# A change to a kernel

A Trainium2 kernel in Tile for eight cores. Each change is traced through the code before it is run; then its result is given, and at the end why.

## The inputs

From the reference program:

~~~python
kernel_name = 'mk_prb_d2_jaxref_r8_9c1601'
~~~

The reference program's inputs, by name, type and shape, before any split over the cores:

~~~text
L0_attn_hidden_states: bfloat16 [2, 1024, 256]
L0_attn_q_w: bfloat16 [256, 256]
L0_attn_q_b: bfloat16 [256]
L0_attn_k_w: bfloat16 [256, 256]
L0_attn_k_b: bfloat16 [256]
L0_attn_v_w: bfloat16 [256, 256]
L0_attn_v_b: bfloat16 [256]
L0_attn_o_w: bfloat16 [256, 256]
L0_attn_o_b: bfloat16 [256]
L0_ffn_W_up: bfloat16 [1024, 256]
L0_ffn_W_gate: bfloat16 [1024, 256]
L0_ffn_W_down: bfloat16 [256, 1024]
L1_attn_q_w: bfloat16 [256, 256]
L1_attn_k_w: bfloat16 [256, 256]
L1_attn_v_w: bfloat16 [256, 256]
L1_attn_q_b: bfloat16 [256]
L1_attn_k_b: bfloat16 [256]
L1_attn_v_b: bfloat16 [256]
L1_attn_out_w: bfloat16 [256, 256]
L1_attn_out_b: bfloat16 [256]
L1_ffn_SU_ug: bfloat16 [256]
L1_ffn_SU_dp: bfloat16 [1024]
L1_ffn_Wscale_ug: bfloat16 [2048]
L1_ffn_Wscale_dp: bfloat16 [256]
L1_ffn_W_up: bfloat16 [1024, 256]
L1_ffn_W_gate: bfloat16 [1024, 256]
L1_ffn_W_down: bfloat16 [256, 1024]
~~~

## The kernel

This version passes the check below. Lines that stand in the diff are not repeated here, as marked.

~~~python
import ml_dtypes
import numpy as np
from concourse import mybir
import concourse.bass as bass
AF = mybir.ActivationFunctionType
OP = mybir.AluOpType
AX = mybir.AxisListType
BF = mybir.dt.bfloat16
F32 = mybir.dt.float32
ALL = ("core_a", "core_b", "hbm")
GROUPS = [list(range(8))]
def input_shard_spec():
    spec = {"L0_attn_hidden_states": ("core_a", ("core_b", "hbm"), None)}
    for n in ("L0_attn_q_w", "L0_attn_k_w", "L0_attn_v_w", "L0_attn_o_w",
              "L1_attn_q_w", "L1_attn_k_w", "L1_attn_v_w", "L1_attn_out_w",
              "L0_ffn_W_up", "L0_ffn_W_gate",
              "L1_ffn_W_up", "L1_ffn_W_gate", "L1_ffn_W_down"):
        spec[n] = (ALL, None)
    spec["L0_ffn_W_down"] = (None, ALL)
    spec["L1_ffn_Wscale_dp"] = (ALL,)
    return spec
def _hadamard(n):
    h = np.ones((1, 1), np.float32)
    while h.shape[0] < n:
        h = np.block([[h, h], [h, -h]])
    return h.astype(np.float32)
def kernel(tc, ins, outs):
    nc = tc.nc
    V, S, G, PE, SP = nc.vector, nc.scalar, nc.gpsimd, nc.tensor, nc.sync
    out = outs[0]
    of = out[:, :, :].flatten_outer_dims()
    p = np.arange(128)
    h128 = _hadamard(128)
    eye = np.eye(128, dtype=np.float32)
    blk = (p[:, None] // 16 == p[None, :] // 16).astype(np.float32)
    cst_a = nc.inline_tensor(np.concatenate([eye, -eye], 1).astype(ml_dtypes.bfloat16), name="cst_a")
    cst_b = nc.inline_tensor(np.concatenate([blk, h128, -h128], 1).astype(ml_dtypes.bfloat16), name="cst_b")
    inv = 1.0 / 10000.0 ** (np.arange(0, 16, 2, dtype=np.float32) / 16)
    ang = np.arange(1024, dtype=np.float32)[None, :] * inv[p % 8][:, None].astype(np.float32)
    sgn = np.where(p % 16 < 8, -1.0, 1.0)[:, None]
    rope = np.zeros((128, 4, 2, 256), np.float32)
    rope[:, :, 0, :] = np.cos(ang).reshape(128, 4, 256)
    rope[:, :, 1, :] = (np.sin(ang) * sgn).reshape(128, 4, 256)
    rope_d = nc.inline_tensor(rope.transpose(1, 0, 2, 3).copy(), name="rope_tab")
    ET = mybir.EngineType
    with tc.sbuf_pool(name="sb", bufs=1) as sb, \
            tc.manual_schedule(engines={ET.PE, ET.Activation, ET.DVE, ET.Pool, ET.SP}):
        def T(shape, dt, name):
            return sb.tile(shape, dt, name=name)
        def mm(o, l, r, first, last=False):
# ... lines 51 to 58 stand in the diff
        cctx = tc.collective(replica_groups=GROUPS, shared_outs=[t[:] for t in gat.values()], sems=len(gat))
        cc = cctx.__enter__()
        gsem = dict(zip(gat, cc.sems))
        def bcast(n, src, pat="R p f -> S p R f"):
            cc.remote_dma_broadcast_einops(gat[n][:], src, remote_sem=gsem[n], repeat=pat)
            cc.wait_inc(gsem[n], 16, acquire=[gat[n][:]])
        u0 = T([128, 3, 256], BF, "u0")
        SP.dma_start(out=u0[:, 0, :], in_=ins["L0_ffn_W_up"][:, :])
        SP.dma_start(out=u0[:, 1, :], in_=ins["L0_ffn_W_gate"][:, :])
        SP.dma_start(out=u0[:, 2, :].rearrange("p (t e) -> p t e", t=2),
                     in_=ins["L0_ffn_W_down"][:, :].rearrange("(t p) e -> p t e", p=128))
        ca = T([128, 256], BF, "ca")
        SP.dma_start(out=ca[:], in_=cst_a[:, :])
        wn0 = T([128, 256], BF, "wn0")
# ... lines 73 to 79 stand in the diff
        rowb = T([128, 8, 256], BF, "rowb")
        V.memset(rowb[:], 0.0)
        rows = {}
        for i, n in enumerate(("L0_attn_k_b", "L0_attn_v_b", "L0_attn_q_b", "L0_attn_o_b", "L1_attn_k_b",
                               "L1_attn_v_b", "L1_attn_q_b", "L1_attn_out_b")):
            rows[n] = rowb[:, i, :]
        def row_dma(n):
            SP.dma_start(out=rows[n][0:1, :], in_=ins[n][:].unsqueeze(0))
        wn1 = T([128, 256], BF, "wn1")
        for i, n in enumerate(("q", "k", "v", "out")):
            SP.dma_start(out=wn1[32 * i:32 * i + 32, :], in_=ins[f"L1_attn_{n}_w"][:, :])
        for n in ("L0_attn_k_b", "L0_attn_v_b", "L0_attn_q_b"):
            row_dma(n)
        pid_g = G.partition_id()
        brA = T([12, 128], BF, "brA")
        wsc = ins["L1_ffn_Wscale_ug"][:].rearrange("(a r p) -> a r p", a=2, r=8)
        G.dma_start(out=brA[0:2, :].unsqueeze(1), in_=wsc[:, bass.ds(pid_g, 1), :])
        u1 = T([128, 2, 256], BF, "u1")
        SP.dma_start(out=cbm[:], in_=cst_b[:, :])
        SP.dma_start(out=brA[2:4, :], in_=ins["L1_ffn_SU_ug"][:].rearrange("(t p) -> t p", t=2))
        SP.dma_start(out=brA[4:12, :], in_=ins["L1_ffn_SU_dp"][:].rearrange("(t p) -> t p", t=8))
        SP.dma_start(out=u1[:, 0, :], in_=ins["L1_ffn_W_up"][:, :])
        SP.dma_start(out=u1[:, 1, :], in_=ins["L1_ffn_W_gate"][:, :])
        for n in ("L0_attn_o_b", "L1_attn_k_b", "L1_attn_q_b", "L1_attn_v_b"):
            row_dma(n)
        pid_sp = SP.partition_id()
        cs = T([128, 2, 256], F32, "cs")
        pos = SP.snap(pid_sp % 4)
        SP.dma_start(out=cs[:].unsqueeze(0).rearrange("a p b c -> p a b c"),
                     in_=rope_d[bass.ds(pos, 1), :, :, :].rearrange("a p b c -> p a b c"))
        d1 = T([32, 1024], BF, "d1")
        SP.dma_start(out=d1[:], in_=ins["L1_ffn_W_down"][:, :])
        dsc = T([32, 1], BF, "dsc")
        SP.dma_start(out=dsc[:], in_=ins["L1_ffn_Wscale_dp"][:].unsqueeze(1))
        row_dma("L1_attn_out_b")
        wrm = T([128, 512], BF, "wrm")
        V.memset(wrm[:], 0.0)
        ones = T([128, 256], BF, "ones")
        V.memset(ones[:], 0.0)
        V.memset(ones[0:1, :], 1.0)
        rsw = T([128, 2, 256], BF, "rsw")
        V.memset(rsw[:], 0.0)
        onesf = T([128, 128], F32, "onesf")
        V.memset(onesf[:], 1.0)
        pwr = T([128, 2], F32, "pwr")
        V.memset(pwr[:], -0.5)
        epsc = T([128, 1], F32, "epsc")
# ... lines 127 to 146 stand in the diff
        ajunk = T([128, 3, 256], BF, "ajunk")
        for i in range(3):
            S.activation(ajunk[:, i, :], u0[:, i, :], AF.Abs, accum_out=asum[:, i:i + 1])
        easum = gat["easum"]
        bcast("easum", asum[:])
        def ln_stats(src, tag):
            mv = T([128, 2, 2], F32, f"mv{tag}")
            ve = T([128, 2], F32, f"ve{tag}")
            rs = T([128, 2], F32, f"rs{tag}")
            for t in range(2):
                st = T([128, 6], F32, f"st{tag}{t}")
                V.bn_stats(out=st[:], in_=src[:, t, :])
                V.bn_aggr(out=mv[:, t, :], in_=st[:])
                V.tensor_scalar(ve[:, t:t + 1], mv[:, t, 1:2], 1e-5, None, OP.add)
                G.tensor_tensor(rs[:, t:t + 1], ve[:, t:t + 1], pwr[:, 0:1], OP.pow)
            return mv, rs
# ... lines 163 to 169 stand in the diff
                    PE.transpose(pt[kt][:, t, :], xn[:, t, 128 * kt:128 * kt + 128], ident)
            S.copy(xt[:, 0, :], fl(pt[0][:]))
# ... lines 172 to 179 stand in the diff
        S.copy(wt0[:], fl(pw0[:]))
        e0 = gat["e0"]
# ... lines 182 to 188 stand in the diff
        V.tensor_reduce(tsum[:], pas[:].rearrange("p (r c) -> p c r", c=3), AX.X, OP.add)
        scl = T([128, 3], F32, "scl")
        V.tensor_scalar(scl[:], tsum[:], 1.0 / 262144.0, 1e-8, OP.mult, OP.add)
        thr = T([128, 2, 3], F32, "thr")
        V.tensor_scalar(thr[:, 0, :], scl[:], 0.5, None, OP.mult)
# ... lines 194 to 217 stand in the diff
        S.copy(wt1[:, :, 0:128], pw1[:])
        wsrc = pw1[:, :, 0:64].rearrange("p k (g a d) -> p k g a d", a=2, d=8)
        wsv = wt1[:, :, 128:192].rearrange("p k (g a d) -> p k g a d", a=2, d=8)
# ... lines 221 to 230 stand in the diff
            mm(pk[t][:], ones[:, 0:128], rows["L0_attn_k_b"], True)
            for kt in range(2):
                mm(pk[t][:], xt0[:, kt, 128 * t:128 * t + 128], e0v[:, kt, 1, :], False, kt == 1)
            S.activation(mk[:, t, :], pk[t][:], AF.Relu, scale=-1.0)
            S.activation(mk[:, t, :], mk[:, t, :], AF.Exp, scale=-1.0)
            V.scalar_tensor_tensor(kp[:, t, :], pk[t][:], 0.0, mk[:, t, :], OP.max, OP.add)
        for t in range(2):
            mm(pv0[:, t, :], ones[:, 0:128], rows["L0_attn_v_b"], t == 0)
# ... lines 239 to 260 stand in the diff
        V.tensor_copy(kvs[:, :, 16:17], pc[:, :, 128:129])
# ... lines 262 to 287 stand in the diff
        kbd = T([128, 2, 136], BF, "kbd")
        maskv = mask.rearrange("p (h e) -> p h e", h=8)
        for m in range(2):
# ... lines 291 to 313 stand in the diff
        wt3 = T([128, 2, 2, 128], BF, "wt3")
        for k2 in range(2):
            S.activation(wt3[:, :, k2, :], ph1[:, :, k2, :], AF.Copy, scale=su_ug[:, k2:k2 + 1])
# ... lines 317 to 359 stand in the diff
        ek = [gat["ek0"], gat["ek1"]]
        ev = gat["ev"]
        def proj(pp, mi, n, m):
            bs = (rows[n], rsw[:, 1 - mi, :])
            for j, mm_ in enumerate((mi, mi + 4)):
                mm(pp[:, j, :], bs[j][:, 128 * m:128 * m + 128], ones[:, :], j == 0)
                for kt in range(2):
                    mm(pp[:, j, :], e1v[:, kt, mm_, 128 * m:128 * m + 128], xt1[:, kt, :], False, kt == 1)
        def ropes(dst, pp, m):
            ra = sb.tile([128, 2, 256], F32, name="ra", tag="ra", bufs=2)
# ... lines 370 to 385 stand in the diff
                mm(pv[:, t, :], xt1[:, kt, 128 * t:128 * t + 128], e1v[:, kt, 2, :], False, kt == 1)
        vn = T([128, 2, 256], BF, "vn")
# ... lines 388 to 396 stand in the diff
        h1 = T([128, 8, 256], BF, "h1")
# ... lines 398 to 406 stand in the diff
            S.activation(fl(th1[:, 2 * h:2 * h + 2, :]), fl(pf[:]), AF.Tanh, scale=0.5)
            pgs.append(pf)
        def ffn1_silu(h):
            V.scalar_tensor_tensor(fl(gt1[:, 2 * h:2 * h + 2, :]), fl(th1[:, 2 * h:2 * h + 2, :]), 1.0, fl(pgs[h][:]), OP.add, OP.mult)
        kb = [T([128, 4, 2, 128], BF, f"kb{m}") for m in range(2)]
        def kcopy(m):
            V.tensor_copy(kb[m][:].rearrange("p r t c -> p r (t c)"), ek[m][:, bass.ds(b4, 4), :])
        def vcopy():
# ... lines 415 to 465 stand in the diff
            V.tensor_copy(wa[:], ph2[:])
            src, dst = wa, wb
            for g in (1, 2, 4):
                sv = src[:].rearrange("p (a b c) -> p a b c", b=2, c=32 * g)
                dv = dst[:].rearrange("p (a b c) -> p a b c", b=2, c=32 * g)
                V.tensor_tensor(dv[:, :, 0, :], sv[:, :, 0, :], sv[:, :, 1, :], OP.add)
                V.tensor_tensor(dv[:, :, 1, :], sv[:, :, 0, :], sv[:, :, 1, :], OP.subtract)
                src, dst = dst, src
            wt4 = T([128, 8, 32], BF, "wt4")
            V.tensor_tensor(wt4[:], src[:].rearrange("p (t c) -> p t c", t=8),
                            su_dp.unsqueeze(2).to_broadcast([128, 8, 32]), OP.mult)
            bcast("e3b", fl(wt4[:]))
        e3b = gat["e3b"]
        e3bv = e3b[:].rearrange("p r (t c) -> p r t c", t=8)
# ... lines 480 to 486 stand in the diff
            f = i - 1
            for t in range(2):
                mm(y1[:, t, :], h1[:, f, 128 * t:128 * t + 128], e3bv[:, :, f, :], False)
# ... lines 490 to 496 stand in the diff
                mm(pq1[0][:, j, :], e1v[:, kt, 4 * j, 128:256], xt1[:, kt, :], False, kt == 1)
            if j == 1:
# ... lines 499 to 566 stand in the diff
~~~

## The check

Each version is built for the chip and then run in the instruction-level simulator with its race detector on. The run must end, and the outputs must be finite and agree with the reference within bounds. A version can fail by a data race, a semaphore race, a deadlock, NaN or inf, wrong values, a read of memory that it has not written, or a refusal by the build. The simulator fills memory that was never written with NaN and refuses most reads of bytes that still belong to an earlier tile. Tile gives a tile its slot at its first write; tiles of one tag take their slots in the order in which the code first writes them, while other ready work may be reordered; a deadlock over slots is found when the kernel is built.

## Change 1, to the kernel above

~~~diff
--- before.py
+++ after.py
@@ -51,8 +51,8 @@
             PE.matmul(o, lhsT=l, rhs=r, start=first, stop=last, skip_group_check=True)
         def fl(ap):
             return ap.rearrange("p a b -> p (a b)")
-        gshape = {"easum": [128, 8, 3], "e0": [128, 8, 8, 32], "e2a": [128, 8, 512], "ekv": [128, 8, 34],
-                  "e2b": [128, 8, 256], "e1": [128, 12, 8, 32], "e3a": [128, 8, 512], "ek0": [128, 8, 256],
+        gshape = {"easum": [128, 8, 3], "e0": [128, 8, 8, 32], "e2u": [128, 8, 256], "e2g": [128, 8, 256],
+                  "ekv": [128, 8, 34], "e2b": [128, 8, 256], "e1": [128, 12, 8, 32], "e3a": [128, 8, 512], "ek0": [128, 8, 256],
                   "ev": [128, 8, 512], "ek1": [128, 8, 256], "e3b": [128, 8, 256], "fin0": [128, 8, 256],
                   "fin1": [128, 8, 256]}
         gat = {n: T(sh, F32 if n in ("easum", "ekv") else BF, n) for n, sh in gshape.items()}
@@ -73,7 +73,7 @@
         x = T([128, 2, 256], BF, "x")
         SP.dma_start(out=x[:], in_=ins["L0_attn_hidden_states"][0, :, :].rearrange("(t p) d -> p t d", p=128))
         for i, n in enumerate(("q", "k", "v", "o")):
-            G.dma_start(out=wn0[32 * i:32 * i + 32, :], in_=ins[f"L0_attn_{n}_w"][:, :])
+            (SP, SP, G, G)[i].dma_start(out=wn0[32 * i:32 * i + 32, :], in_=ins[f"L0_attn_{n}_w"][:, :])
         cbm = T([128, 384], BF, "cbm")
         ident, nident = ca[:, 0:128], ca[:, 128:256]
         mask, had, nhad = cbm[:, 0:128], cbm[:, 128:256], cbm[:, 256:384]
@@ -127,20 +127,18 @@
         V.memset(epsc[:], 1e-6)
         va = T([128, 2, 2, 130], BF, "va")
         V.memset(va[:, :, :, 128:130], 1.0)
-        vb = T([128, 8, 16, 18], BF, "vb")
-        V.memset(vb[:, :, :, 16:18], 1.0)
         pid_v = V.partition_id()
         b4 = V.snap((pid_v // 4) * 4)
         dum = T([128, 1], F32, "dum")
         S.activation(dum[:], epsc[:], AF.Exp)
         psa = tc.psum_pool(name="psa", bufs=1)
         pa = psa.__enter__()
-        def PA(shape, dt, name):
-            return pa.tile(shape, dt, name=name, tag="A", bufs=4)
-        def PB(shape, dt, name):
-            return pa.tile(shape, dt, name=name, tag="B", bufs=4)
+        nps = [0]
+        def PS(bank, shape, dt, name):
+            nps[0] += 1
+            return pa.tile(shape, dt, name=name, tag=f"p{nps[0]}", bufs=1, offset=2048 * bank)
         def warm(n, cols=512):
-            w = PA([128, 512], F32, "w")
+            w = PS(7, [128, 512], F32, "w")
             for _ in range(n):
                 mm(w[:, 0:cols], wrm[:, 0:128], wrm[:, 0:cols], True, True)
         asum = T([128, 3], F32, "asum")
@@ -163,7 +161,7 @@
         def ln_apply(src, mv, rs, tag):
             xn = T([128, 2, 256], BF, f"xn{tag}")
             xt = T([128, 2, 256], BF, f"xt{tag}")
-            pt = [PA([128, 2, 128], BF, f"pt{tag}{kt}") for kt in range(2)]
+            pt = [PS((3, 4)[kt], [128, 2, 128], BF, f"pt{tag}{kt}") for kt in range(2)]
             for t in range(2):
                 V.tensor_scalar(xn[:, t, :], src[:, t, :], mv[:, t, 0:1], rs[:, t:t + 1], OP.subtract, OP.mult)
                 for kt in range(2):
@@ -172,8 +170,7 @@
             V.tensor_copy(xt[:, 1, :], fl(pt[1][:]))
             return xt
         warm(8)
-        y0 = PB([128, 2, 256], F32, "y0")
-        pw0 = PA([128, 2, 128], BF, "pw0")
+        pw0 = PS(0, [128, 2, 128], BF, "pw0")
         for kt in range(2):
             PE.transpose(pw0[:, kt, :], wn0[:, 128 * kt:128 * kt + 128], ident)
         wt0 = T([128, 256], BF, "wt0")
@@ -182,7 +179,7 @@
         bcast("e0", wt0[:].rearrange("p (a c) -> p a c", c=32), "R p a c -> S p a R c")
         e0v = e0[:].rearrange("p (k m) r c -> p k m (r c)", k=2)
         mv0, rs0 = ln_stats(x, "0")
-        pas = PA([128, 24], F32, "pas")
+        pas = PS(1, [128, 24], F32, "pas")
         mm(pas[:], onesf[:], fl(easum[:]), True, True)
         warm(5)
         tsum = T([128, 3], F32, "tsum")
@@ -194,24 +191,25 @@
         V.tensor_scalar(thr[:, 1, :], scl[:], -0.5, None, OP.mult)
         hs0 = thr[:, 0, 0:1]
         tq = T([128, 3, 2, 256], BF, "tq")
-        wt2 = T([128, 768], BF, "wt2")
-        pw2 = [PA([128, 4, 128], F32, "pw2a"), PA([128, 2, 128], F32, "pw2b")]
-        def quant(i):
+        wt2 = T([128, 3, 256], BF, "wt2")
+        def quant(i, bank):
             V.tensor_scalar(tq[:, i, 0, :], u0[:, i, :], thr[:, 0, i:i + 1], None, OP.is_gt)
             V.tensor_scalar(tq[:, i, 1, :], u0[:, i, :], thr[:, 1, i:i + 1], None, OP.is_lt)
+            pw2 = PS(bank, [128, 2, 128], F32, "pw2")
             for h in range(2):
-                o = pw2[i // 2][:, 2 * (i % 2) + h, :]
-                mm(o, tq[:, i, 0, 128 * h:128 * h + 128], ident, i in (0, 2) and h == 0)
-                mm(o, tq[:, i, 1, 128 * h:128 * h + 128], nident, False, True)
-        quant(0)
-        quant(1)
-        S.copy(wt2[:, 0:512], fl(pw2[0][:]))
-        e2a, e2b = gat["e2a"], gat["e2b"]
-        bcast("e2a", wt2[:, 0:512])
-        e2av = e2a[:].rearrange("p r (i k c) -> p r i k c", i=2, k=2)
+                mm(pw2[:, h, :], tq[:, i, 0, 128 * h:128 * h + 128], ident, h == 0)
+                mm(pw2[:, h, :], tq[:, i, 1, 128 * h:128 * h + 128], nident, False, True)
+            S.copy(wt2[:, i, :], fl(pw2[:]))
+            bcast(("e2u", "e2g", "e2b")[i], wt2[:, i, :])
+        quant(0, 2)
         xt0 = ln_apply(x, mv0, rs0, "0")
-        warm(4)
-        pw1 = PA([128, 2, 128], BF, "pw1")
+        quant(1, 5)
+        e2 = [gat["e2u"][:].rearrange("p r (k c) -> p r k c", k=2), gat["e2g"][:].rearrange("p r (k c) -> p r k c", k=2)]
+        e2b = gat["e2b"]
+        vb = T([128, 8, 16, 32], BF, "vb")
+        V.memset(vb[:, :, :, 16:32], 0.0)
+        V.memset(vb[:, :, :, 16:17], 1.0)
+        pw1 = PS(0, [128, 2, 128], BF, "pw1")
         for kt in range(2):
             PE.transpose(pw1[:, kt, :], wn1[:, 128 * kt:128 * kt + 128], ident)
         wt1 = T([128, 2, 192], BF, "wt1")
@@ -221,10 +219,28 @@
         for a in range(2):
             S.copy(wsv[:, :, :, a, :], wsrc[:, :, :, 1 - a, :])
         e1 = gat["e1"]
-        bcast("e1", wt1[:].rearrange("p a (m c) -> p (a m) c", c=32), "R p a c -> S p a R c")
         e1v = e1[:].rearrange("p (k m) r c -> p k m (r c)", k=2)
-        pk = [PA([128, 256], F32, f"pk{t}") for t in range(2)]
-        pv0 = PB([128, 2, 256], F32, "pv0")
+        warm(2)
+        h0 = T([128, 8, 256], BF, "h0")
+        th = T([128, 4, 512], BF, "th")
+        ta = T([128, 4, 512], BF, "ta")
+        gg = T([128, 4, 512], BF, "gg")
+        def ffn0_mm(i, fp, bank):
+            pf = PS(bank, [128, 2, 256], F32, "pf")
+            for f in range(2):
+                for kt in range(2):
+                    mm(pf[:, f, :], e2[i][:, 2 * fp + f, kt, :], xt0[:, kt, :], kt == 0 and f == 0, kt == 1)
+            return pf
+        def ffn0_up(fp, bank):
+            pf = ffn0_mm(0, fp, bank)
+            S.activation(th[:, fp, :], fl(pf[:]), AF.Tanh, scale=hs0)
+            V.scalar_tensor_tensor(ta[:, fp, :], th[:, fp, :], 1.0, fl(pf[:]), OP.add, OP.mult)
+        def ffn0_gate(fp, bank, eng):
+            pf = ffn0_mm(1, fp, bank)
+            S.activation(gg[:, fp, :], fl(pf[:]), AF.Copy, scale=cprod[:])
+            eng.tensor_tensor(fl(h0[:, 2 * fp:2 * fp + 2, :]), ta[:, fp, :], gg[:, fp, :], OP.mult)
+        pk = [PS((1, 5)[t], [128, 256], F32, f"pk{t}") for t in range(2)]
+        pv0 = PS(3, [128, 2, 256], F32, "pv0")
         mk = T([128, 2, 256], F32, "mk")
         kp = T([128, 2, 256], BF, "kp")
         for t in range(2):
@@ -239,22 +255,11 @@
             for kt in range(2):
                 mm(pv0[:, t, :], xt0[:, kt, 128 * t:128 * t + 128], e0v[:, kt, 2, :], False, kt == 1)
         S.copy(va[:, :, :, 0:128], pv0[:].rearrange("p t (m c) -> p t m c", m=2))
-        pq = PB([128, 2, 256], F32, "pq")
-        for m in range(2):
-            mm(pq[:, m, :], rows["L0_attn_q_b"][:, 128 * m:128 * m + 128], ones[:, :], m == 0)
-            for kt in range(2):
-                mm(pq[:, m, :], e0v[:, kt, 0, 128 * m:128 * m + 128], xt0[:, kt, :], False, kt == 1)
-        quant(2)
-        S.copy(wt2[:, 512:768], fl(pw2[1][:]))
-        mq = T([128, 2, 256], F32, "mq")
-        qp = T([128, 2, 256], BF, "qp")
-        S.activation(mq[:], pq[:], AF.Relu, scale=-1.0)
-        S.activation(mq[:], mq[:], AF.Exp, scale=-1.0)
-        pc = PB([128, 2, 130], F32, "pc")
+        ffn0_up(0, 2)
+        pc = PS(1, [128, 2, 130], F32, "pc")
         for t in range(2):
             for m in range(2):
                 mm(pc[:, m, :], kp[:, t, 128 * m:128 * m + 128], va[:, t, m, :], m == 0 and t == 0, t == 1)
-        warm(6)
         kvm = T([128, 2, 128], F32, "kvm")
         V.tensor_tensor(kvm[:], pc[:, :, 0:128], mask.unsqueeze(1).to_broadcast([128, 2, 128]), OP.mult)
         kvs = T([128, 2, 17], F32, "kvs")
@@ -262,26 +267,23 @@
         V.tensor_reduce(kvs[:, :, 0:16], kvm[:].rearrange("p m (h e) -> p m e h", h=8), AX.X, OP.add)
         ekv = gat["ekv"]
         bcast("ekv", fl(kvs[:]))
-        V.scalar_tensor_tensor(fl(qp[:]), fl(pq[:]), 0.0, fl(mq[:]), OP.max, OP.add)
-        bcast("e2b", wt2[:, 512:768])
+        ffn0_up(1, 0)
         cprod = T([128, 1], F32, "cprod")
         V.tensor_scalar(cprod[:], scl[:, 0:1], scl[:, 1:2], scl[:, 2:3], OP.mult, OP.mult)
         V.tensor_scalar(cprod[:], cprod[:], 0.5, None, OP.mult)
-        h0 = T([128, 8, 256], BF, "h0")
-        def ffn0(fp):
-            pf = [PA([128, 2, 256], F32, f"pf{i}") for i in range(2)]
-            for i in range(2):
-                for f in range(2):
-                    for kt in range(2):
-                        mm(pf[i][:, f, :], e2av[:, 2 * fp + f, i, kt, :], xt0[:, kt, :], kt == 0 and f == 0, kt == 1)
-            th = sb.tile([128, 512], BF, name="th", tag="th", bufs=2)
-            gg = sb.tile([128, 512], BF, name="gg", tag="gg", bufs=2)
-            ta = sb.tile([128, 512], BF, name="ta", tag="ta", bufs=2)
-            S.activation(th[:], fl(pf[0][:]), AF.Tanh, scale=hs0)
-            S.activation(gg[:], fl(pf[1][:]), AF.Copy, scale=cprod[:])
-            V.scalar_tensor_tensor(ta[:], th[:], 1.0, fl(pf[0][:]), OP.add, OP.mult)
-            V.tensor_tensor(fl(h0[:, 2 * fp:2 * fp + 2, :]), ta[:], gg[:], OP.mult)
-        ffn0(0)
+        pq = PS(4, [128, 2, 256], F32, "pq")
+        for m in range(2):
+            mm(pq[:, m, :], rows["L0_attn_q_b"][:, 128 * m:128 * m + 128], ones[:, :], m == 0)
+            for kt in range(2):
+                mm(pq[:, m, :], e0v[:, kt, 0, 128 * m:128 * m + 128], xt0[:, kt, :], False, kt == 1)
+        mq = T([128, 2, 256], F32, "mq")
+        qp = T([128, 2, 256], BF, "qp")
+        S.activation(mq[:], pq[:], AF.Relu, scale=-1.0)
+        S.activation(mq[:], mq[:], AF.Exp, scale=-1.0)
+        V.scalar_tensor_tensor(fl(qp[:]), fl(pq[:]), 0.0, fl(mq[:]), OP.max, OP.add)
+        ffn0_up(2, 5)
+        quant(2, 7)
+        bcast("e1", wt1[:].rearrange("p a (m c) -> p (a m) c", c=32), "R p a c -> S p a R c")
         kvt = T([128, 34], F32, "kvt")
         V.tensor_reduce(kvt[:], ekv[:, bass.ds(b4, 4), :].rearrange("p r f -> p f r"), AX.X, OP.add)
         kvtv = kvt[:].rearrange("p (m f) -> p m f", m=2)
@@ -291,23 +293,71 @@
             V.tensor_scalar(kbd[:, m, 128:136], maskv[:, :, 0], kvtv[:, m, 16:17], None, OP.mult)
             V.tensor_tensor(kbd[:, m, 0:128].rearrange("p (h e) -> p h e", h=8), maskv,
                             kvtv[:, m, 0:16].unsqueeze(1).to_broadcast([128, 8, 16]), OP.mult)
-        pcb = PA([128, 12], BF, "pcb")
+        ffn0_gate(0, 2, G)
+        ffn0_up(3, 3)
+        an = T([128, 2, 256], BF, "an")
+        rz0 = T([128, 2, 2, 8], F32, "rz0")
+        pn = []
+        for t in range(2):
+            pn.append(PS((1, 4)[t], [128, 2, 136], F32, f"pn{t}"))
+            for m in range(2):
+                mm(pn[t][:, m, :], qp[:, m, 128 * t:128 * t + 128], kbd[:, m, :], m == 0, True)
+        ffn0_gate(1, 0, G)
+        for t in range(2):
+            V.tensor_scalar(rz0[:, t, :, :], pn[t][:, :, 128:136], 1e-6, None, OP.add)
+        for t in range(2):
+            V.reciprocal(rz0[:, t, :, :], rz0[:, t, :, :])
+        for t in range(2):
+            for m in range(2):
+                V.tensor_tensor(an[:, t, 128 * m:128 * m + 128].rearrange("p (h e) -> p h e", h=8),
+                                pn[t][:, m, 0:128].rearrange("p (h e) -> p h e", h=8),
+                                rz0[:, t, m, :].unsqueeze(2).to_broadcast([128, 8, 16]), OP.mult)
+        ffn0_gate(2, 2, V)
+        y0 = PS(6, [128, 2, 256], F32, "y0")
+        for t in range(2):
+            mm(y0[:, t, :], ones[:, 0:128], rows["L0_attn_o_b"], t == 0)
+            mm(y0[:, t, :], ident, x[:, t, :], False)
+        pat = PS(1, [128, 2, 256], BF, "pat")
+        for t in range(2):
+            for m in range(2):
+                PE.transpose(pat[:, m, 128 * t:128 * t + 128], an[:, t, 128 * m:128 * m + 128], ident)
+        ffn0_gate(3, 5, V)
+        at0 = T([128, 2, 256], BF, "at0")
+        S.copy(at0[:], pat[:])
+        for f in range(4):
+            for t in range(2):
+                mm(y0[:, t, :], h0[:, f, 128 * t:128 * t + 128], e2b[:, f, :], False)
+        for t in range(2):
+            for m in range(2):
+                mm(y0[:, t, :], at0[:, m, 128 * t:128 * t + 128], e0v[:, m, 3, :], False)
+        for f in range(4, 8):
+            for t in range(2):
+                mm(y0[:, t, :], h0[:, f, 128 * t:128 * t + 128], e2b[:, f, :], False, f == 7)
+        pcb = PS(7, [128, 12], BF, "pcb")
         PE.transpose(pcb[:], brA[:], ident[0:12, 0:12])
         cb = T([128, 12], F32, "cb")
         S.copy(cb[:], pcb[:])
         su_ug, su_dp = cb[:, 2:4], cb[:, 4:12]
         du = T([128, 2, 128], BF, "du")
         for i in range(2):
-            V.tensor_scalar(du[:, i, :], ident, cb[:, i:i + 1], (1.0 / 32.0, 1.0 / 16.0)[i], OP.mult, OP.mult)
-        pu1 = PA([128, 4, 128], F32, "pu1")
+            G.tensor_scalar(du[:, i, :], ident, cb[:, i:i + 1], (1.0 / 32.0, 1.0 / 16.0)[i], OP.mult, OP.mult)
+        for i, n in enumerate(("L1_attn_k_b", "L1_attn_q_b")):
+            for a in range(2):
+                G.tensor_copy(rsw[0:1, i, :].rearrange("p (g a d) -> p g a d", a=2, d=8)[:, :, a, :],
+                              rows[n][0:1, :].rearrange("p (g a d) -> p g a d", a=2, d=8)[:, :, 1 - a, :])
+        par = T([128, 2], F32, "par")
+        pm = mask.rearrange("p (a b) -> p a b", b=32)
+        mv1, rs1 = ln_stats(y0, "1")
+        for e in range(2):
+            V.tensor_reduce(par[:, e:e + 1], pm[:, :, 16 * e:16 * e + 1].rearrange("p a b -> p (a b)"), AX.X, OP.max)
+        pu1 = PS(0, [128, 4, 128], F32, "pu1")
         for i in range(2):
             for kt in range(2):
                 mm(pu1[:, 2 * i + kt, :], u1[:, i, 128 * kt:128 * kt + 128], du[:, i, :], i == 0 and kt == 0, True)
         ut = T([128, 4, 128], BF, "ut")
         S.copy(ut[:], pu1[:])
         utv = ut[:].rearrange("p (i k) c -> p i k c", i=2)
-        ffn0(1)
-        ph1 = PB([128, 2, 2, 128], F32, "ph1")
+        ph1 = PS(2, [128, 2, 2, 128], F32, "ph1")
         for k2 in range(2):
             for kt in range(2):
                 mm(ph1[:, :, k2, :], nhad if (k2 == 1 and kt == 1) else had, utv[:, :, kt, :], k2 == 0 and kt == 0, kt == 1)
@@ -317,43 +367,8 @@
         e3a = gat["e3a"]
         e3av = e3a[:].rearrange("p r (i k c) -> p r i k c", i=2, k=2)
         bcast("e3a", wt3[:].rearrange("p a b c -> p (a b c)"))
-        an = T([128, 2, 256], BF, "an")
-        rz0 = T([128, 2, 2, 8], F32, "rz0")
-        pn = []
-        for t in range(2):
-            pn.append(PB([128, 2, 136], F32, f"pn{t}"))
-            for m in range(2):
-                mm(pn[t][:, m, :], qp[:, m, 128 * t:128 * t + 128], kbd[:, m, :], m == 0, True)
-        for t in range(2):
-            V.tensor_scalar(rz0[:, t, :, :], pn[t][:, :, 128:136], 1e-6, None, OP.add)
-            V.reciprocal(rz0[:, t, :, :], rz0[:, t, :, :])
-        for t in range(2):
-            for m in range(2):
-                V.tensor_tensor(an[:, t, 128 * m:128 * m + 128].rearrange("p (h e) -> p h e", h=8),
-                                pn[t][:, m, 0:128].rearrange("p (h e) -> p h e", h=8),
-                                rz0[:, t, m, :].unsqueeze(2).to_broadcast([128, 8, 16]), OP.mult)
-        ffn0(2)
-        pat = PB([128, 2, 256], BF, "pat")
-        for t in range(2):
-            for m in range(2):
-                PE.transpose(pat[:, m, 128 * t:128 * t + 128], an[:, t, 128 * m:128 * m + 128], ident)
-        at0 = T([128, 2, 256], BF, "at0")
-        S.copy(at0[:], pat[:])
-        ffn0(3)
-        for t in range(2):
-            mm(y0[:, t, :], ones[:, 0:128], rows["L0_attn_o_b"], t == 0)
-            mm(y0[:, t, :], ident, x[:, t, :], False)
-            for m in range(2):
-                mm(y0[:, t, :], at0[:, m, 128 * t:128 * t + 128], e0v[:, m, 3, :], False)
-        for i, n in enumerate(("L1_attn_k_b", "L1_attn_q_b")):
-            for a in range(2):
-                G.tensor_copy(rsw[0:1, i, :].rearrange("p (g a d) -> p g a d", a=2, d=8)[:, :, a, :],
-                              rows[n][0:1, :].rearrange("p (g a d) -> p g a d", a=2, d=8)[:, :, 1 - a, :])
-        for f in range(8):
-            for t in range(2):
-                mm(y0[:, t, :], h0[:, f, 128 * t:128 * t + 128], e2b[:, f, :], False, f == 7)
-        warm(10)
-        mv1, rs1 = ln_stats(y0, "1")
+        x1 = T([128, 2, 256], F32, "x1")
+        warm(4)
         xt1 = ln_apply(y0, mv1, rs1, "1")
         kT = T([128, 2, 256], BF, "kT")
         qT = T([128, 2, 256], BF, "qT")
@@ -370,16 +385,15 @@
             V.tensor_tensor(ra[:], pp[:], cs[:], OP.mult)
             V.tensor_tensor(dst[:, m, :], ra[:, 0, :], ra[:, 1, :], OP.add)
         qm = T([128, 2, 2, 2, 128], BF, "qm")
-        par = T([128, 2], F32, "par")
-        pm = mask.rearrange("p (a b) -> p a b", b=32)
         def qmask(m):
             for e in range(2):
                 V.tensor_scalar(qm[:, m, :, e, :], qT[:, m, :].rearrange("p (t c) -> p t c", t=2), par[:, e:e + 1], None, OP.mult)
-        pk0 = PA([128, 2, 256], F32, "pk0")
+        S.copy(x1[:], y0[:])
+        pk0 = PS(0, [128, 2, 256], F32, "pk0")
         proj(pk0, 1, "L1_attn_k_b", 0)
         ropes(kT, pk0, 0)
         bcast("ek0", kT[:, 0, :])
-        pv = PB([128, 2, 256], F32, "pv")
+        pv = PS(1, [128, 2, 256], F32, "pv")
         for t in range(2):
             mm(pv[:, t, :], ones[:, 0:128], rows["L1_attn_v_b"], t == 0)
             for kt in range(2):
@@ -388,9 +402,7 @@
         S.copy(vn[:], pv[:])
         ev = gat["ev"]
         bcast("ev", fl(vn[:]))
-        for e in range(2):
-            V.tensor_reduce(par[:, e:e + 1], pm[:, :, 16 * e:16 * e + 1].rearrange("p a b -> p (a b)"), AX.X, OP.max)
-        pq0 = PA([128, 2, 256], F32, "pq0")
+        pq0 = PS(2, [128, 2, 256], F32, "pq0")
         proj(pq0, 0, "L1_attn_q_b", 0)
         ropes(qT, pq0, 0)
         qmask(0)
@@ -398,9 +410,8 @@
         th1 = T([128, 8, 256], BF, "th1")
         gt1 = T([128, 8, 256], BF, "gt1")
         pgs = []
-        x1 = T([128, 2, 256], F32, "x1")
-        def ffn1_gate(h, pool):
-            pf = pool([128, 2, 256], F32, "pg")
+        def ffn1_gate(h, bank):
+            pf = PS(bank, [128, 2, 256], F32, "pg")
             for f in range(2):
                 for kt in range(2):
                     mm(pf[:, f, :], e3av[:, 2 * h + f, 1, kt, :], xt1[:, kt, :], kt == 0 and f == 0, kt == 1)
@@ -415,51 +426,39 @@
             for t in range(2):
                 V.tensor_copy(vb[:].rearrange("p (r t) h c -> p r t h c", t=2)[:, :, t, :, 0:16],
                               ev[:, bass.ds(b4, 4), 256 * t:256 * t + 256].rearrange("p r (h c) -> p r h c", h=16))
-        ffn1_gate(0, PA)
-        ffn1_gate(1, PA)
+        ffn1_gate(0, 3)
+        ffn1_gate(1, 6)
         ffn1_silu(0)
         kcopy(0)
         ffn1_silu(1)
-        pk1 = PB([128, 2, 256], F32, "pk1")
+        pk1 = PS(4, [128, 2, 256], F32, "pk1")
         proj(pk1, 1, "L1_attn_k_b", 1)
-        ffn1_gate(2, PB)
-        ffn1_gate(3, PB)
-        V.tensor_copy(x1[:], y0[:])
+        ffn1_gate(2, 5)
+        ffn1_gate(3, 7)
         ropes(kT, pk1, 1)
         bcast("ek1", kT[:, 1, :])
-        ffn1_silu(2)
-        ffn1_silu(3)
-        vcopy()
-        psa.__exit__(None, None, None)
-        psb = tc.psum_pool(name="psb", bufs=1)
-        ps = psb.__enter__()
-        def PS_S(shape, dt, name):
-            return ps.tile(shape, dt, name=name, tag="S", bufs=2)
-        def PS_O(shape, dt, name):
-            return ps.tile(shape, dt, name=name, tag="O", bufs=2)
-        def PS_M(shape, dt, name):
-            return ps.tile(shape, dt, name=name, tag="M", bufs=1)
         y1 = None
         pus = [None] * 4
         def ffn1_up(f):
             h = f // 2
             if f % 2 == 0:
-                pus[h] = PS_M([128, 2, 256], F32, "pu")
+                pus[h] = PS(7, [128, 2, 256], F32, "pu")
             for kt in range(2):
                 mm(pus[h][:, f % 2, :], e3av[:, f, 0, kt, :], xt1[:, kt, :], kt == 0 and f % 2 == 0, kt == 1)
             if f % 2 == 1:
                 V.tensor_tensor(h1[:, 2 * h:2 * h + 2, :], gt1[:, 2 * h:2 * h + 2, :], pus[h][:], OP.mult)
+        dt_ = T([128, 256], BF, "dt_")
         def down_weights():
             dscf = T([32, 1], F32, "dscf")
             V.tensor_scalar(dscf[:], dsc[:], 1.0 / 32.0, None, OP.mult)
             d1s = T([32, 1024], BF, "d1s")
             V.tensor_scalar(d1s[:], d1[:], dscf[:], None, OP.mult)
-            pd1 = PS_M([128, 8, 32], BF, "pd1")
+            pd1 = PS(7, [128, 8, 32], BF, "pd1")
             for t in range(8):
                 PE.transpose(pd1[:, t, :], d1s[:, 128 * t:128 * t + 128], ident[0:32, 0:32])
-            dt_ = T([128, 256], BF, "dt_")
             V.tensor_copy(dt_[:], fl(pd1[:]))
-            ph2 = PS_M([128, 256], F32, "ph2")
+        def down_hadamard():
+            ph2 = PS(7, [128, 256], F32, "ph2")
             mm(ph2[:], had, dt_[:], True, True)
             wa = T([128, 256], F32, "wa")
             wb = T([128, 256], F32, "wb")
@@ -480,7 +479,7 @@
         def ffn1_down(i):
             nonlocal y1
             if i == 0:
-                y1 = ps.tile([128, 2, 256], F32, name="y1", tag="Y", bufs=1)
+                y1 = PS(6, [128, 2, 256], F32, "y1")
                 for t in range(2):
                     mm(y1[:, t, :], ones[:, 0:128], rows["L1_attn_out_b"], t == 0)
                 return
@@ -490,7 +489,7 @@
         pq1 = [None]
         def q1(j):
             if j == 0:
-                pq1[0] = PS_M([128, 2, 256], F32, "pq1")
+                pq1[0] = PS(7, [128, 2, 256], F32, "pq1")
             bs = (rows["L1_attn_q_b"], rsw[:, 1, :])
             mm(pq1[0][:, j, :], bs[j][:, 128:256], ones[:, :], j == 0)
             for kt in range(2):
@@ -499,68 +498,86 @@
                 ropes(qT, pq1[0], 1)
                 qmask(1)
                 kcopy(1)
-        side = {1: lambda: q1(0), 2: lambda: q1(1)}
-        for f in range(8):
-            side[4 + f] = lambda f=f: ffn1_up(f)
-        side[12] = down_weights
-        for i in range(9):
-            side[20 + i] = lambda i=i: ffn1_down(i)
         fin = [gat["fin0"], gat["fin1"]]
-        def scores(qt, m, jp, kp2):
-            s = PS_S([128, 2, 2, 256], F32, "s")
+        chunks = [(qt, m, jp, kp2) for qt in range(2) for m in range(2) for jp in range(2) for kp2 in range(4)]
+        prs = [None] * 32
+        po = {}
+        def scores(ci):
+            qt, m, jp, kp2 = chunks[ci]
+            s = PS(2 * (ci % 2), [128, 2, 2, 256], F32, "s")
             for kt in range(2):
                 for j in range(2):
                     r0 = 32 * (2 * jp + j)
                     mm(s[:, j, kt, :], kb[m][r0:r0 + 32, kp2, kt, :],
                        qm[r0:r0 + 32, m, qt, :, :].rearrange("p a b -> p (a b)"), kt == 0, True)
-            pr = sb.tile([128, 2, 2, 2, 128], BF, name="pr", tag="pr", bufs=6)
-            S.activation(pr[:].rearrange("p a b c d -> p (a b c d)"),
+            prs[ci] = sb.tile([128, 2, 2, 2, 128], BF, name="pr", tag="pr", bufs=7)
+            S.activation(prs[ci][:].rearrange("p a b c d -> p (a b c d)"),
                          s[:].rearrange("p a b c -> p (a b c)"), AF.Exp, scale=0.25)
-            return pr
-        def values(po, pr, m, jp, kp2, first):
-            for j in range(2):
-                for e in range(2):
-                    hd = 8 * m + 2 * (2 * jp + j) + e
-                    for kt in range(2):
-                        mm(po[:, hd, :], pr[:, j, kt, e, :], vb[:, 2 * kp2 + kt, hd, 0:17], first, kp2 == 3 and kt == 1)
-                        first = False
-        def finish(qt, po):
-            rz = T([128, 16], F32, f"rz{qt}")
-            V.reciprocal(rz[:], po[:, :, 16])
-            on = T([128, 16, 16], BF, f"on{qt}")
-            V.tensor_tensor(on[:], po[:, :, 0:16], rz[:].unsqueeze(2).to_broadcast([128, 16, 16]), OP.mult)
-            pot = PS_M([128, 2, 128], BF, f"pot")
-            onf = fl(on[:])
-            for m in range(2):
-                PE.transpose(pot[:, m, :], onf[:, 128 * m:128 * m + 128], ident)
-            ot = T([128, 2, 128], BF, f"ot{qt}")
-            V.tensor_copy(ot[:], pot[:])
-            for m in range(2):
-                mm(y1[:, qt, :], ot[:, m, :], e1v[:, m, 3, :], False, m == 1)
+        def values(ci):
+            qt, m, jp, kp2 = chunks[ci]
+            if jp == 0 and kp2 == 0:
+                po[qt, m] = PS(4 + m, [128, 2, 128], F32, "po")
+            for kt in range(2):
+                for j in range(2):
+                    for e in range(2):
+                        c = 2 * j + e
+                        mm(po[qt, m][32 * c:32 * c + 32, jp, :], vb[:, 2 * kp2 + kt, 8 * m + 4 * jp + c, :],
+                           prs[ci][:, j, kt, e, :], jp == 0 and kp2 == 0 and kt == 0, kp2 == 3 and kt == 1)
+        ost = {}
+        def norm_a(qt, m):
+            o = T([128, 2, 128], BF, f"oT{qt}{m}")
+            (S.copy if qt == 1 and m == 1 else V.tensor_copy)(o[:], po[qt, m][:])
+            ost[qt, m] = o
+        def norm_b(qt, m):
+            pt = PS(4 + m, [128, 2, 4, 32], BF, "pto")
+            for g in range(2):
+                PE.transpose(pt[:, g, :, :].rearrange("p a b -> p (a b)"), ost[qt, m][:, g, :], ident)
+            rz = T([128, 2, 4], F32, f"rz{qt}{m}")
+            V.reciprocal(rz[:], pt[:, :, :, 16])
+            on = T([128, 2, 4, 16], BF, f"on{qt}{m}")
+            V.tensor_tensor(on[:], pt[:, :, :, 0:16], rz[:].unsqueeze(3).to_broadcast([128, 2, 4, 16]), OP.mult)
+            ost[qt, m] = on
+        def norm_c(qt, m):
+            pt = PS(4 + m, [128, 128], BF, "ptc")
+            PE.transpose(pt[:], ost[qt, m][:].rearrange("p a b c -> p (a b c)"), ident)
+            ot = T([128, 128], BF, f"ot{qt}{m}")
+            V.tensor_copy(ot[:], pt[:])
+            ost[qt, m] = ot
+        def norm_d(qt, m):
+            mm(y1[:, qt, :], ost[qt, m][:], e1v[:, m, 3, :], False, m == 1)
+        def store(qt):
             res = T([128, 256], BF, f"res{qt}")
             V.tensor_tensor(res[:], y1[:, qt, :], x1[:, qt, :], OP.add)
             bcast(f"fin{qt}", res[:])
             SP.dma_start(out=of.rearrange("(r t p) d -> t p r d", t=2, p=128)[qt], in_=fin[qt][:])
-        chunks = [(qt, m, jp, kp2) for qt in range(2) for m in range(2) for jp in range(2) for kp2 in range(4)]
-        pos_ = [None, None]
-        prs = []
-        LAG = 3
-        def late(i):
-            qt, m, jp, kp2 = chunks[i]
-            first = pos_[qt] is None
-            if first:
-                pos_[qt] = PS_O([128, 16, 17], F32, "po")
-            values(pos_[qt], prs[i], m, jp, kp2, first)
-        for ci, c in enumerate(chunks):
-            prs.append(scores(*c))
+        side = {i: [] for i in range(32)}
+        side[1] += [lambda: q1(0), lambda: ffn1_silu(2)]
+        side[2] += [lambda: q1(1), lambda: ffn1_silu(3)]
+        for f in range(8):
+            side[4 + f].append(lambda f=f: ffn1_up(f))
+        side[13].append(down_weights)
+        side[14].append(down_hadamard)
+        for i in range(9):
+            side[18 + i].append(lambda i=i: ffn1_down(i))
+        LAG = 4
+        for k, (qt, m) in enumerate(((0, 0), (0, 1), (1, 0))):
+            c0 = 8 * k + 7 + LAG
+            for d, fn in ((0, norm_a), (1, norm_b), (2, norm_c)):
+                side[c0 + d].append(lambda fn=fn, qt=qt, m=m: fn(qt, m))
+        side[27] += [lambda: norm_d(0, 0), lambda: norm_d(0, 1), lambda: store(0)]
+        side[29].append(lambda: norm_d(1, 0))
+        for ci in range(32):
+            scores(ci)
+            if ci == 3:
+                vcopy()
             if ci >= LAG:
-                late(ci - LAG)
-            if ci in side:
-                side[ci]()
-            if ci == 28:
-                finish(0, pos_[0])
-        for i in range(LAG):
-            late(32 - LAG + i)
-        finish(1, pos_[1])
-        psb.__exit__(None, None, None)
+                values(ci - LAG)
+            for fn in side[ci]:
+                fn()
+        for ci in range(32 - LAG, 32):
+            values(ci)
+        for fn in (norm_a, norm_b, norm_c, norm_d):
+            fn(1, 1)
+        store(1)
+        psa.__exit__(None, None, None)
         cctx.__exit__(None, None, None)
~~~

### Trace

1. The diff, hunk by hunk.
- `gshape`: `e2a` [128,8,512] becomes `e2u` and `e2g`, each [128,8,256]. `sems=len(gat)` grows by one.
- The `wn0` loads: q and k move from the G queue to the SP queue.
- PSUM: tags A and B (4 slots each) are replaced by `PS(bank, ...)`, with a fresh tag per tile, `bufs=1` and `offset=2048 * bank`. Pool `psb` disappears and one pool lives to the end.
- `quant(i, bank)` now makes its own `pw2`, copies it and broadcasts it.
- `vb` becomes [128,8,16,32], with a zero and one fill moved later.
- Layer 0 FFN is split into `ffn0_up` and `ffn0_gate`, with `th`, `ta`, `gg` as [128,4,512]. Two products go to G.
- Layer 0 attention, `y0`, `du`, `rsw`, `par` and `x1` are reordered. `du` moves to G and the `x1` copy to S.
- Layer 1: fixed banks, `ffn1_silu(2)` and `(3)` move into `side`, `down_weights` is split in two, `values` produces a transposed output, and `norm_a` to `norm_d` and `store` are new.

2. Names and sizes of the gathers. `e2[i][:, 2 * fp + f, kt, :]` views 256 columns as (k c) with c=128, giving [128,128], the shape `lhsT` needs. `quant(i)` broadcasts `wt2[:, i, :]`, [128,256], ordered h then column, so k=h. `gsem` is built from `zip(gat, cc.sems)`, so each gather keeps its own semaphore. Closed by those lines.

3. `quant` accumulation. h=0 starts the bank, then `nident` adds. h=1 lacks first, but its columns 128..255 had their bits cleared by the h=0 start, so it overwrites and then adds. The Trainium skill's PSUM page gives exactly this rule. Closed.

4. Operands on G. `eng.tensor_tensor(..., ta, gg, OP.mult)` touches only SBUF. `G.tensor_scalar(du..., ident, cb...)` reads SBUF, with `cb` copied from `pcb` by S. The `rsw` copies are SBUF. No PSUM operand reaches G here. `cprod` is written before `ffn0_gate(0, 2, G)`.

5. Space. `th`, `ta`, `gg` total 12288 bytes against 6144 before. `vb` is 8192 against 4608 and `pr` adds one slot of 2048. The gathers come to about 60 KiB; with the other tiles the total stays below 208 KiB.

6. Banks in layer 0, by code order. Bank 0: `pw0`, `pw1`, up(1), gate(1), `pu1`. Bank 1: `pas`, `pk0` of layer 0, `pc`, `pn0`, `pat`. Bank 2: `pw2`, up(0), gate(0), gate(2), `ph1`. Bank 3: `pt`, `pv0`, up(3), `pt`. Bank 4: `pt`, `pq`, `pn1`, `pt`. Bank 5: `pw2`, `pk1`, up(2), gate(3). Bank 6: `y0`. Bank 7: `w`, `pw2`, `pcb`, `w`. Does any tile have a reader coded after the next tile's first write? `pn[0]` is last read by the `an` products, coded before `pat`. `pq` is last read by the `qp` line, before `pn1`. Each of the others is also consumed before its successor. Closed.

7. Can bank 6 be reused by `ffn1_gate(1, 6)`? `y0` is last read by `S.copy(x1[:], y0[:])`, coded before `pk0`. Closed.

8. Banks entering the score loop. `pgs[0]` is bank 3, `pgs[1]` bank 6, `pgs[2]` bank 5, `pgs[3]` bank 7. `ffn1_silu(0)` and `(1)` come straight after their gates. `scores(0)` takes banks 0 and 1 (4096 bytes) and `scores(1)` takes 2 and 3. `pk0`, `pv`, `pq0` and `pgs[0]` have all been read by then. Closed for banks 0 to 3.

9. Bank 7 in the same stretch. Is `pgs[3]` read before another tile is written at bank 7? The lines are `side[1] += [lambda: q1(0), lambda: ffn1_silu(2)]` and `side[2] += [lambda: q1(1), lambda: ffn1_silu(3)]`. At ci=1, `q1(0)` runs `pq1[0] = PS(7, ...)` and its first matmul writes `pq1[0][:, 0, :]` at offset 14336. The only remaining reader of `pgs[3]`, `fl(pgs[h][:])` in `ffn1_silu(3)`, is coded at ci=2, after `q1(1)`. So bank 7 is asked for while `pgs[3]` is live.

10. What that overlap does. The gate tile can be released only after all its accessors, `ffn1_silu(3)` on V among them. PE at `q1(0)` therefore waits for V to run `ffn1_silu(3)`. V's coded order after `ffn1_silu(2)` is: `ropes(qT, pq1[0], 1)`, `qmask(1)`, `kcopy(1)`, then `ffn1_silu(3)`. `ropes` reads `pq1`, both halves, which PE has not written. `tc.manual_schedule` names PE, Activation, DVE, Pool and SP, so V keeps the coded order. The cycle is: PE `q1(0)` → V `ffn1_silu(3)` → V `ropes` → PE `q1(0)`. Distinct tags do not avoid it, since both tiles have `offset=2048 * 7`.

11. Was this safe before? The old code called `ffn1_silu(2)`, `ffn1_silu(3)`, then left pool `psa`, before any `PS_M` tile was created. The removed block carried that ordering. The remaining question is whether the pool enforces release between tiles of different tags at one offset. If it did not, `ffn1_silu(3)` would read bytes that now belong to `pq1`, which the simulator refuses. Either way bank 7 fails; how the builder treats `offset` is not printed.

12. Remaining bank uses. Bank 5: `pgs[2]` is read at ci=1; `po[0,1]` is first written by `values(8)` at ci=12. Bank 4: `pk1` is read before the loop and `po[0,0]` is written at ci=4. `norm_a(0,0)` is at c0=11, b at 12, c at 13, and `po[1,0]` is written at ci=20. For (0,1): 19, 20, 21, with `po[1,1]` at ci=28. For (1,0): 27, 28, 29. No overlap. Bank 6: `y1` at ci=18, after `pgs[1]`. The later bank 7 tiles `pu` (ci 4 to 11), `pd1` (13) and `ph2` (14) follow one another.

13. `values` arithmetic. Output partitions 32c..32c+31, `lhsT` [128,32], `rhs` [128,128]. First is set at jp=0, kp2=0, kt=0 once per quadrant c. jp=1 writes columns 128..255 whose bits that start cleared. Head 8m+4jp+2j+e matches the old 8m+2(2jp+j)+e. Row 16 holds the sum of weights. Rows 17..31 are zero from `vb[:, :, :, 16:32]`, and `vcopy` at ci=3 precedes `values(0)` at ci=4. After the transpose, column 16 of each 32 is the divisor. Closed.

14. `pr` slots: 7, with lag 4. The slot for chunk 7 is that of chunk 0, read by `values(0)` at ci=4. Closed.

15. Weighing. Everything traced apart from bank 7 closes. The bank 7 overlap follows from fixed code order and holds on every schedule. With release-gated slots it is a cycle between PE and V, expected when the kernel is built. A refused read of another tile's bytes is the second possibility. The forecast is a deadlock.

Verdict before the run: it deadlocks (chance of passing: 5 in 100).

### Result

The version deadlocked.

~~~text
concourse.bass_interp.DeadlockException: Deadlock detected!
Tile pq1_621 (needed by I-622, InstMatmult from kernel.py::51) is waiting for a slot of tag 'p45' of pool 'psa' (bufs=1); live tiles on the bytes of that tag's free slots: pg_595.
If tiles on the same bytes must be live at the same time, give one of them other bytes, for example with offset= or a larger ring window.
Core 0, ins I-623, InstMatmult from kernel.py::51 deadlocked waiting for instruction I-622, InstMatmult from kernel.py::51 to start in instruction I-623
Core 0, ins I-624, InstMatmult from kernel.py::51 deadlocked waiting for instruction I-623, InstMatmult from kernel.py::51 to start in instruction I-624
Core 0, ins I-632, InstActivation from kernel.py::514 deadlocked waiting for instruction I-628, InstMatmult from kernel.py:
~~~

## Trying a fix

Steps 9 and 10 found this: `pq1_621` (tag 'p45', first write I-622) is `q1(0)` asking for bank 7, and live `pg_595` is `pgs[3]`, unread until `ffn1_silu(3)`. A repair must code that read before `q1(0)`. The message is cut after I-628.

~~~diff
--- before.py
+++ after.py
@@ -552,6 +552,6 @@
             SP.dma_start(out=of.rearrange("(r t p) d -> t p r d", t=2, p=128)[qt], in_=fin[qt][:])
         side = {i: [] for i in range(32)}
-        side[1] += [lambda: q1(0), lambda: ffn1_silu(2)]
-        side[2] += [lambda: q1(1), lambda: ffn1_silu(3)]
+        side[1] += [lambda: ffn1_silu(2), lambda: ffn1_silu(3), lambda: q1(0)]
+        side[2] += [lambda: q1(1)]
         for f in range(8):
             side[4 + f].append(lambda f=f: ffn1_up(f))
~~~

V now reads `pgs[2]` and `pgs[3]` before `ropes(qT, pq1[0], 1)`, and both Tanh passes are coded before the loop, so bank 7 frees without waiting on `pq1`. No tile or byte is added. A recount of the printed banks finds no other late reader. The risk left is a hidden fault in the new 32-partition `values` outputs, the `norm` chain or a left-out line, which this deadlock kept from running. Chance of passing: 86 in 100.

The patched version passed the check.

The run confirms that coding the read in `ffn1_silu(3)` before `q1(0)` is enough; the patched version was not run on a chip. The patch cures the fault and gives up only the later placing of the two reads: `ffn1_silu(3)` moves up a chunk, and `ffn1_silu(2)` now stands before `q1(0)` in chunk 1. No other printed place needs mending. One phrase in the cause is false: "unread until `ffn1_silu(3)`". `pgs[3]` is read earlier by the `AF.Tanh` activation in `ffn1_gate`; `ffn1_silu(3)` is its last reader. The sentence "A repair must code that read before `q1(0)`" is too strict. The cycle is already open once V has `ffn1_silu(3)` ahead of `ropes(qT, pq1[0], 1)`, for then PE can wait at `q1(0)` until V has run it; giving `pq1` other bytes is another way, which the message names.

## Why change 1 failed

Distinct tags do not separate tiles that share bytes through `offset=2048 * bank`: the first write of the later tile waits for the last use of the earlier one, and a coded order that puts that use behind a reader of the later tile on the same engine can never run. The code and the message show this. In the kernel before the change, both silu calls stood before `psa.__exit__` and before any `PS_M` tile.

On a chip. The build stops while the instructions are being ordered, so no program exists and nothing reaches a chip.

The trace in hindsight. Steps 9 and 10 decided it. Step 6 holds: the first `w` of its bank 7 list stands for the tiles of `warm(8)`, `warm(5)` and `warm(2)` ahead of `pw2`, and no `w` has a reader. Step 12 holds for the patched version too, which leaves chunks 4 to 14 as they were. The doubt in step 11, whether tiles of different tags at one offset are gated, is settled: the message counts the live tile on the bytes of another tag's slot. No second fault showed. The space sum in step 5 is an estimate, "about 60 KiB"; the build did not complain of space.

To carry over. When tiles are moved from shared tags to fixed PSUM offsets under a manual schedule, list each bank's tiles in code order, deferred lambdas included, and check that no use of one stands, in its engine's coded order, behind an instruction that needs the first write of the next, directly or through other engines. Coding the last use of one before the first write of the next is a simple way to be sure of it, but not the only one.
